# Batching the per-head norm over a whole set: four column-tiled matmuls into one PSUM bank, one inversion per set, and a broadcast of the inverse norms through DRAM

A Trainium2 kernel in raw Bass for eight cores, reviewed for correctness before it was run.

## The reference

~~~python
import numpy as np
import jax
import jax.numpy as jnp
def _softmax(x, axis=-1):
    return jax.nn.softmax(x, axis=axis)
def _gelu(x):
    return jax.nn.gelu(x, approximate=True)
def _silu(x):
    return jax.nn.silu(x)
def _sigmoid(x):
    return jax.nn.sigmoid(x)
def _layernorm(x, axis=-1, eps=1e-5):
    m = jnp.mean(x, axis=axis, keepdims=True)
    v = jnp.var(x, axis=axis, keepdims=True)
    return (x - m) / jnp.sqrt(v + eps)
def _scatter_add(tgt, idx, src, axis=0):
    return tgt.at[idx].add(src)
def _segment_sum(src, seg, n):
    return jax.ops.segment_sum(src, seg, n)
kernel_name = 'mk_sandwich_d1_jaxref_2048_504ff4'
def setup_inputs(seed: int = 0):
    np.random.seed(seed)
    _w = jnp.asarray
    def _L0_attn_setup():
        import jax, jax.numpy as jnp
        import numpy as np
        NUM_HEADS = 16
        def _l2_normalize_complex(z):
            n = jnp.sqrt(jnp.sum(jnp.abs(z) ** 2, axis=-1, keepdims=True))
            return z / n
        key = jax.random.key(seed)
        k1, k2, k3, k4 = jax.random.split(key, 4)
        B, S, D = (4, 4096, 2048)
        scale = 1.0 / np.sqrt(D)
        return {'x': jax.random.normal(k1, (B, S, D), dtype=jnp.float32), 'W_q': jax.random.normal(k2, (D, D), dtype=jnp.float32) * scale, 'W_kv': jax.random.normal(k3, (D, D), dtype=jnp.float32) * scale, 'W_o': jax.random.normal(k4, (D, D), dtype=jnp.float32) * scale}
    _L0_attn_in = _L0_attn_setup()
    def _L0_ffn_setup():
        import jax, jax.numpy as jnp
        import numpy as np
        K = 2
        SCALING = 16.0 / 16.0
        key = jax.random.key(seed)
        ks = jax.random.split(key, 7)
        B, T, D, O, E, R = (2, 4096, 2048, 2048, 8, 16)
        return {'x': jax.random.normal(ks[0], (B, T, D), dtype=jnp.float32), 'W': jax.random.normal(ks[1], (O, D), dtype=jnp.float32) * (1.0 / np.sqrt(D)), 'b': jax.random.normal(ks[2], (O,), dtype=jnp.float32) * 0.02, 'lora_A': jax.random.normal(ks[3], (E, R, D), dtype=jnp.float32) * (1.0 / np.sqrt(D)), 'lora_B': jax.random.normal(ks[4], (E, O, R), dtype=jnp.float32) * 0.02, 'gate_w': jax.random.normal(ks[5], (E, D), dtype=jnp.float32) * 0.02, 'gate_b': jax.random.normal(ks[6], (E,), dtype=jnp.float32) * 0.02}
    _L0_ffn_in = _L0_ffn_setup()
    _d = {
        "L0_attn_x": _L0_attn_in["x"],
        "L0_attn_W_q": _L0_attn_in["W_q"],
        "L0_attn_W_kv": _L0_attn_in["W_kv"],
        "L0_attn_W_o": _L0_attn_in["W_o"],
        "L0_ffn_W": _L0_ffn_in["W"],
        "L0_ffn_b": _L0_ffn_in["b"],
        "L0_ffn_lora_A": _L0_ffn_in["lora_A"],
        "L0_ffn_lora_B": _L0_ffn_in["lora_B"],
        "L0_ffn_gate_w": _L0_ffn_in["gate_w"],
        "L0_ffn_gate_b": _L0_ffn_in["gate_b"],
    }
    _x0 = _d["L0_attn_x"]
    _d["L0_attn_x"] = jax.random.normal(jax.random.fold_in(jax.random.key(seed), 1), (8, 2048, 2048), dtype=_x0.dtype)
    del _x0
    return _d
def reference(L0_attn_x, L0_attn_W_q, L0_attn_W_kv, L0_attn_W_o, L0_ffn_W, L0_ffn_b, L0_ffn_lora_A, L0_ffn_lora_B, L0_ffn_gate_w, L0_ffn_gate_b):
    def _L0_attn_ref(x, W_q, W_kv, W_o):
        import jax, jax.numpy as jnp
        import numpy as np
        NUM_HEADS = 16
        def _l2_normalize_complex(z):
            n = jnp.sqrt(jnp.sum(jnp.abs(z) ** 2, axis=-1, keepdims=True))
            return z / n
        B, S, D = x.shape
        H = NUM_HEADS
        hd = D // H
        q = (x @ W_q.T).reshape(B, S, H, hd)
        kv = (x @ W_kv.T).reshape(B, S, H, hd)
        qf = jnp.fft.fft(q, axis=-1)
        kvf = jnp.fft.fft(kv, axis=-1)
        qf = _l2_normalize_complex(qf)
        kvf = _l2_normalize_complex(kvf)
        kvf = jnp.cumsum(kvf, axis=1)
        qv = qf * kvf
        values_hat = jnp.fft.ifft(qv, axis=-1).real.astype(x.dtype)
        values_hat = values_hat.reshape(B, S, D)
        return values_hat @ W_o.T
    def _L0_ffn_ref(x, W, b, lora_A, lora_B, gate_w, gate_b):
        import jax, jax.numpy as jnp
        import numpy as np
        K = 2
        SCALING = 16.0 / 16.0
        orig_shape = x.shape
        D = orig_shape[-1]
        O = W.shape[0]
        x_flat = x.reshape(-1, D)
        base = x_flat @ W.T + b
        logits = x_flat @ gate_w.T + gate_b
        topk_logits, topk_idx = jax.lax.top_k(logits, K)
        gates = jax.nn.softmax(topk_logits, axis=-1)
        xA = jnp.einsum('nd,erd->ner', x_flat, lora_A)
        delta_all = jnp.einsum('ner,eor->neo', xA, lora_B)
        delta_topk = jnp.take_along_axis(delta_all, topk_idx[:, :, None], axis=1)
        lora_update = jnp.sum(delta_topk * gates[:, :, None], axis=1)
        out = base + SCALING * lora_update
        return out.reshape(*orig_shape[:-1], O)
    x = L0_attn_x
    x = x + _layernorm(_L0_attn_ref(_layernorm(x, axis=-1), L0_attn_W_q, L0_attn_W_kv, L0_attn_W_o), axis=-1)
    x = x + _layernorm(_L0_ffn_ref(_layernorm(x, axis=-1), L0_ffn_W, L0_ffn_b, L0_ffn_lora_A, L0_ffn_lora_B, L0_ffn_gate_w, L0_ffn_gate_b), axis=-1)
    return x
~~~

## The kernel before

This version passed the check below.

~~~python
import numpy as np
import ml_dtypes
import concourse.bass as bass
import concourse.mybir as mybir
from concourse.bass_utils import run_bass_kernel_spmd
F32 = mybir.dt.float32
BF16 = mybir.dt.bfloat16
AF = mybir.ActivationFunctionType
ALU = mybir.AluOpType
D = 2048
S = 2048
NT = 16
HD = 128
NCH = 16
NSET = 16
EPS = 1e-5
NCORES = 8
BF = ml_dtypes.bfloat16
def _host_consts():
    j = np.arange(HD)
    f = np.arange(64)
    ang = 2.0 * np.pi * (np.outer(f, j) % HD) / HD
    alt = np.where(j % 2 == 0, 1.0, -1.0)
    fwd = np.zeros((HD, HD))
    fwd[:64] = np.cos(ang) / 8.0
    fwd[64:] = -np.sin(ang) / 8.0
    fwd[0] = (1.0 + alt) / 16.0
    fwd[64] = (1.0 - alt) / 16.0
    inv = np.zeros((HD, HD))
    inv[:, :64] = np.cos(ang).T / 128.0
    inv[:, 64:] = -np.sin(ang).T / 128.0
    inv[:, 0] = (1.0 + alt) / 256.0
    inv[:, 64] = (1.0 - alt) / 256.0
    bones = np.zeros((HD, HD))
    bones[:64, :64] = 1.0
    bones[64:, 64:] = 1.0
    sgn = -np.ones((HD, 1), dtype=np.float32)
    sgn[0] = 1.0
    sgn[64] = 1.0
    return dict(phit=np.ascontiguousarray(fwd.T).astype(BF), psi=inv.astype(BF),
                bones=bones.astype(BF), ident=np.eye(HD).astype(BF), sgn=sgn)
class Lane:
    def __init__(self, nc, name):
        self.sem = nc.alloc_semaphore("s_" + name)
        self.name = name
        self.count = 0
        self.stream = []
        self.passed = {}
    def wait(self, *tokens):
        for tok in tokens:
            if tok is None:
                continue
            name, sem, val = tok
            if self.passed.get(name, 0) >= val:
                continue
            self.passed[name] = val
            self.stream.append(lambda e, s=sem, v=val: e.wait_ge(s, v))
    def do(self, fn):
        self.stream.append(fn)
    def mark(self, fn):
        self.count += 1
        self.stream.append(lambda e: fn(e).then_inc(self.sem, 1))
        return (self.name, self.sem, self.count)
    def drain(self):
        self.stream.append(lambda e: e.drain())
    def play(self, e):
        for fn in self.stream:
            fn(e)
class Landing:
    def __init__(self, nc, name):
        self.sem = nc.alloc_semaphore("d_" + name)
        self.name = name
        self.count = 0
    def start(self, lane, out, in_):
        self.count += 16
        lane.do(lambda e: e.dma_start(out, in_).then_inc(self.sem, 16))
        return (self.name, self.sem, self.count)
def build_nc():
    nc = bass.Bass("TRN2", target_bir_lowering=False,
                   dynamic_dma_scratch_size=16384)
    xt_d = nc.dram_tensor("xt", [4, 128, 8192], F32, kind="ExternalInput")
    x_d = nc.dram_tensor("x", [S, D], F32, kind="ExternalInput")
    wq_d = nc.dram_tensor("wq", [D, D], F32, kind="ExternalInput")
    wkv_d = nc.dram_tensor("wkv", [D, D], F32, kind="ExternalInput")
    wot_d = nc.dram_tensor("wot", [D, D], F32, kind="ExternalInput")
    wt_d = nc.dram_tensor("wt", [D, D], F32, kind="ExternalInput")
    agw_d = nc.dram_tensor("agw", [128, NCH * 136], F32, kind="ExternalInput")
    bbt_d = nc.dram_tensor("bbt", [128, D], F32, kind="ExternalInput")
    bias_d = nc.dram_tensor("bias", [128, D], F32, kind="ExternalInput")
    gb_d = nc.dram_tensor("gb", [128, 8], F32, kind="ExternalInput")
    phit_d = nc.dram_tensor("phit", [HD, HD], BF16, kind="ExternalInput")
    psi_d = nc.dram_tensor("psi", [HD, HD], BF16, kind="ExternalInput")
    bones_d = nc.dram_tensor("bones", [HD, HD], BF16, kind="ExternalInput")
    ident_d = nc.dram_tensor("ident", [HD, HD], BF16, kind="ExternalInput")
    sgn_d = nc.dram_tensor("sgn", [HD, 1], F32, kind="ExternalInput")
    x1s_d = nc.dram_tensor("x1s", [S, D], BF16, kind="Internal")
    wos_d = nc.dram_tensor("wos", [128, 4 * 8192], BF16, kind="Internal")
    out_d = nc.dram_tensor("out", [S, D], F32, kind="ExternalOutput")
    XT = nc.alloc_sbuf_tensor("XT", [128, 32768], BF16)
    VH = nc.alloc_sbuf_tensor("VH", [128, 32768], BF16)
    WK = nc.alloc_sbuf_tensor("WK", [128, 39936], BF16)
    XTF = XT.bitcast(F32)
    WKF = WK.bitcast(F32)
    PHIT = nc.alloc_sbuf_tensor("PHIT", [HD, HD], BF16)
    PSI = nc.alloc_sbuf_tensor("PSI", [HD, HD], BF16)
    BONES = nc.alloc_sbuf_tensor("BONES", [HD, HD], BF16)
    IDENT = nc.alloc_sbuf_tensor("IDENT", [HD, HD], BF16)
    SM = nc.alloc_sbuf_tensor("SM", [128, 176], F32)
    RAW = [WK[:, i * 2048:(i + 1) * 2048] for i in range(4)]
    WF = [WK[:, 8192 + i * 4096:8192 + (i + 1) * 4096] for i in range(3)]
    KT = WK[:, 20480:24576]
    QT = WK[:, 24576:28672]
    KT2 = VH[:, 10 * 2048:12 * 2048]
    KC = WK[:, 28672:32768]
    SQ2 = [WK[:, 32768 + i * 1536:32768 + i * 1536 + 1024] for i in range(2)]
    SQS = [WK[:, 33792 + i * 1536:33792 + i * 1536 + 512] for i in range(2)]
    LNT = [WKF[:, 17920 + i * 512:17920 + (i + 1) * 512] for i in range(2)]
    INV = [WK[:, 37888 + i * 512:37888 + (i + 1) * 512] for i in range(2)]
    T1A = VH[:, 14 * 2048:16 * 2048]
    T1B = WK[:, 0:4096]
    STG = [VH[:, 12 * 2048:13 * 2048], VH[:, 13 * 2048:14 * 2048]]
    AGW = WK[:, 28672:30848]
    BBT = WK[:, 30848:32896]
    X = [WK[:, 32896:34944], WK[:, 34944:36992]]
    XN = [WK[:, 36992:39040], WK[:, 26624:28672]]
    XAS = [WK[:, 39040 + i * 128:39040 + (i + 1) * 128] for i in range(2)]
    XAST = [WK[:, 39296 + i * 128:39296 + (i + 1) * 128] for i in range(2)]
    BIAS = XTF[:, 13312:15360]
    X1R = [XT[:, 8192 + i * 2048:8192 + (i + 1) * 2048] for i in range(3)]
    Y = [XTF[:, 7168 + i * 2048:7168 + (i + 1) * 2048] for i in range(3)]
    def wchunk(c, lo, hi):
        base = WK if c < 13 else XT
        off = c * 2048 if c < 13 else (c - 13) * 2048
        return base[:, off + lo:off + hi]
    SGN = SM[:, 0:1]
    EPSC = SM[:, 1:2]
    ZERO = SM[:, 2:3]
    SUM = [SM[:, 3 + i:4 + i] for i in range(2)]
    NMEAN = [SM[:, 5 + i:6 + i] for i in range(2)]
    ST = SM[:, 8:32]
    MV = SM[:, 32:34]
    LV = SM[:, 34:35]
    RS = SM[:, 35:36]
    NMR = SM[:, 36:37]
    ST3 = SM[:, 40:64]
    MV3 = SM[:, 64:66]
    LV3 = SM[:, 66:67]
    RS3 = SM[:, 67:68]
    GBB = SM[:, 72:80]
    LG = SM[:, 80:88]
    M8 = SM[:, 88:96]
    EX = SM[:, 96:104]
    W8 = SM[:, 104:112]
    ST8 = SM[:, 120:168]
    NM1 = SM[:, 112:113]
    GS = SM[:, 113:114]
    GR = SM[:, 114:115]
    PS = nc.alloc_psum_tensor("PS", [128, 4096], F32)
    PSB = PS.bitcast(BF16)
    def bank(b, lo=0, hi=512):
        return PS[:, b * 512 + lo:b * 512 + hi]
    pe = Lane(nc, "pe")
    act = Lane(nc, "act")
    dve = Lane(nc, "dve")
    pool = Lane(nc, "pool")
    sp = Lane(nc, "sp")
    l_const = [Landing(nc, "const%d" % i) for i in range(6)]
    t_phit = l_const[0].start(sp, PHIT[:, :], phit_d.ap())
    t_bones = l_const[1].start(sp, BONES[:, :], bones_d.ap())
    dve.do(lambda e: e.memset(ZERO, 0.0))
    t_eps = dve.mark(lambda e: e.memset(EPSC, EPS))
    act.wait(t_eps)
    act.do(lambda e: e.activation(LV, EPSC, AF.Ln))
    raw_jobs = [("w", 0, 0), ("w", 0, 1), ("w", 1, 0), ("w", 1, 1)]
    for s in range(2, NSET):
        raw_jobs += [("w", s, 0), ("w", s, 1)]
        raw_jobs += [("o", 2 * (s - 2), 0), ("o", 2 * (s - 2) + 1, 0)]
    raw_slot = {job: i % 4 for i, job in enumerate(raw_jobs)}
    l_raw = [Landing(nc, "raw%d" % i) for i in range(4)]
    raw_landed = {}
    raw_free = [None] * 4
    def raw_load(job):
        kind, s, a = job
        i = raw_slot[job]
        if kind == "w":
            src = wkv_d if s % 2 == 0 else wq_d
            h = 2 * (s // 2) + a
        else:
            src, h = wot_d, s
        pool.wait(raw_free[i])
        raw_landed[job] = l_raw[i].start(pool, RAW[i], src.ap()[h * 128:(h + 1) * 128, :])
    NPART = [8, 4, 8, 4]
    l_xt = [[Landing(nc, "xt%d_%d" % (b, k)) for k in range(NPART[b])] for b in range(4)]
    xt_landed = {}
    def xt_load(b):
        w = 8192 // NPART[b]
        xt_landed[b] = [
            l_xt[b][k].start(pool, XT[:, b * 8192 + k * w:b * 8192 + (k + 1) * w],
                             xt_d.ap()[b, :, k * w:(k + 1) * w])
            for k in range(NPART[b])]
    centered = {}
    ncent = [0]
    def center(job):
        i = raw_slot[job]
        k = ncent[0] % 2
        ncent[0] += 1
        act.wait(raw_landed[job])
        t_sum = act.mark(lambda e: e.activation(RAW[i], RAW[i], AF.Identity, accum_out=SUM[k]))
        dve.wait(t_sum)
        dve.do(lambda e: e.tensor_scalar_mul(NMEAN[k], SUM[k], -1.0 / D))
        dve.drain()
        centered[job] = dve.mark(lambda e: e.tensor_scalar(RAW[i], RAW[i], NMEAN[k], None, ALU.add))
    bank_free = [None] * 8
    nfold = [0]
    FIRST_FOLDS = [4, 5, 6, 7, 0, 1, 2, 3, 4, 5, 6, 7, 4, 5, 6, 7]
    FOLD = [4, 5, 6]
    def fold_bank():
        n = nfold[0]
        return FIRST_FOLDS[n] if n < 16 else FOLD[n % 3]
    wf_ready = [[] for _ in range(NSET)]
    wf_free = [None] * 3
    def fold_evac(b, t_mm, dst, src, lane):
        lane.wait(t_mm)
        if lane is act:
            tok = act.mark(lambda e: e.activation(dst, src, AF.Identity))
        else:
            tok = dve.mark(lambda e: e.tensor_copy(dst, src))
        bank_free[b] = tok
        nfold[0] += 1
        return tok
    def fold_w(job, g, lane=act):
        _, s, a = job
        i = raw_slot[job]
        b = fold_bank()
        pe.wait(t_phit, centered[job], bank_free[b])
        tok = None
        for k in range(4):
            c = 4 * g + k
            def mm(e, k=k, c=c):
                return e.matmul(bank(b, k * 128, (k + 1) * 128), RAW[i][:, c * 128:(c + 1) * 128],
                                PHIT[:, :], start=True, stop=True)
            if k == 3:
                tok = pe.mark(mm)
            else:
                pe.do(mm)
        if g == 3:
            raw_free[i] = tok
        src = bank(b).rearrange("p (c r f) -> p c r f", c=4, r=2)
        dst = WF[s % 3].rearrange("p (c r a f) -> p c r a f", c=16, r=2, a=2)[
            :, 4 * g:4 * g + 4, :, a, :]
        lane.wait(wf_free[s % 3])
        wf_ready[s].append(fold_evac(b, tok, dst, src, lane))
    l_stg = [[Landing(nc, "stg%d%d" % (i, r)) for r in range(2)] for i in range(2)]
    stg_out = [[None, None], [None, None]]
    stg_full = {}
    def fold_o(job, nn):
        h = job[1]
        i = raw_slot[job]
        b = fold_bank()
        pe.wait(t_psi, raw_landed[job], bank_free[b])
        tok = pe.mark(lambda e: e.matmul(bank(b), PSI[:, :], RAW[i][:, nn * 512:(nn + 1) * 512],
                                         start=True, stop=True))
        if nn == 3:
            raw_free[i] = tok
        act.wait(*stg_out[h % 2])
        stg_full.setdefault(h, []).append(
            fold_evac(b, tok, STG[h % 2][:, nn * 512:(nn + 1) * 512], bank(b), act))
    def store_o(h):
        p, a = h // 2, h % 2
        sp.wait(*stg_full[h])
        dst = wos_d.ap().rearrange("q (n c i) -> q n c i", n=4, c=16)
        src = STG[h % 2].rearrange("q (n i) -> q n i", n=4)
        for r in range(2):
            stg_out[h % 2][r] = l_stg[h % 2][r].start(
                sp, dst[a * 64:(a + 1) * 64, :, 2 * p + r, :], src[r * 64:(r + 1) * 64])
    slots = [(0, 0), (1, 0), (0, 1), (1, 1), (0, 2), (1, 2), (0, 3), (1, 3)]
    slots += [(s, b) for s in range(2, NSET) for b in range(4)]
    slot_done = {}
    evac_tok = {}
    sq_tok = {}
    norm_tok = [None, None]
    inv_free = [None, None]
    kt_free = [None]
    qt_free = [None]
    block_last = {}
    def project(i, order, fills):
        s, b = slots[i]
        bk = 2 * (i % 2)
        fills = sorted(fills, key=lambda f: f[0])
        pe.wait(*wf_ready[s])
        pe.wait(bank_free[bk], bank_free[bk + 1])
        for n, (r, c) in enumerate(order):
            if s < 2:
                pe.wait(xt_landed[b][c * NPART[b] // NCH])
            def mm_r(e, c=c, bk=bk, r=r):
                return e.matmul(bank(bk + r), WF[s % 3][:, c * 256 + r * 128:c * 256 + (r + 1) * 128],
                                XT[:, b * 8192 + c * 512:b * 8192 + (c + 1) * 512],
                                start=(c == 0), stop=(c == NCH - 1))
            if (r, c) == (1, NCH - 1):
                slot_done[i] = wf_free[s % 3] = block_last[b] = pe.mark(mm_r)
            else:
                pe.do(mm_r)
            while fills and fills[0][0] == n + 1:
                fills.pop(0)[1]()
    def spec(s):
        if s == 2:
            return KT2
        return KT if s % 2 == 0 else QT
    def evacuate(i):
        s, b = slots[i]
        dst = spec(s).rearrange("p (r t) -> p r t", r=2)[:, :, b * 512:(b + 1) * 512]
        bk = 2 * (i % 2)
        src = PS[:, bk * 512:(bk + 2) * 512].rearrange("p (r t) -> p r t", r=2)
        act.wait(slot_done[i])
        if s != 2:
            act.wait(kt_free[0] if s % 2 == 0 else qt_free[0])
        evac_tok[i] = act.mark(lambda e: e.activation(dst, src, AF.Identity))
        bank_free[bk] = bank_free[bk + 1] = evac_tok[i]
    def square(i):
        s, b = slots[i]
        src = spec(s).rearrange("p (r t) -> p r t", r=2)[:, :, b * 512:(b + 1) * 512]
        sq = SQ2[i % 2]
        dve.wait(evac_tok[i], norm_tok[i % 2])
        dve.do(lambda e: e.tensor_mul(sq.rearrange("p (r t) -> p r t", r=2), src, src))
        dve.drain()
        sq_tok[i] = dve.mark(lambda e: e.tensor_add(SQS[i % 2], sq[:, 0:512], sq[:, 512:1024]))
    def norm(i):
        b = 7
        pe.wait(t_bones, sq_tok[i], bank_free[b])
        norm_tok[i % 2] = pe.mark(lambda e: e.matmul(bank(b), BONES[:, :], SQS[i % 2],
                                                     start=True, stop=True))
    inv_tok = {}
    def invert(i):
        b = 7
        act.wait(norm_tok[i % 2])
        bank_free[b] = act.mark(lambda e: e.activation(LNT[i % 2], bank(b), AF.Ln))
        act.drain()
        act.wait(inv_free[i % 2])
        inv_tok[i] = act.mark(lambda e: e.activation(INV[i % 2], LNT[i % 2], AF.Exp, scale=-0.5))
    def normalize(i):
        s, b = slots[i]
        t = spec(s).rearrange("p (r t) -> p r t", r=2)[:, :, b * 512:(b + 1) * 512]
        inv = INV[i % 2][:, None, :].broadcast_to([128, 2, 512])
        dve.wait(inv_tok[i])
        inv_free[i % 2] = dve.mark(lambda e: e.tensor_mul(t, t, inv))
        dve.drain()
    vh_ready = {}
    def scan(p, r):
        zb = ZERO.broadcast_to([128, 2048])
        tok = dve.mark(lambda e: e.tensor_tensor_scan(
            KC[:, r * 2048:(r + 1) * 2048], spec(2 * p)[:, r * 2048:(r + 1) * 2048], zb, 0.0, ALU.add, ALU.add))
        if r == 1:
            dve.drain()
            kt_free[0] = tok
    def product(p, step):
        t1 = T1A if p < 7 else T1B
        lo, hi = t1[:, 0:2048], t1[:, 2048:4096]
        if step == 0:
            dve.do(lambda e: e.tensor_mul(t1, QT, KC))
            dve.drain()
        elif step == 1:
            dve.wait(t_sgn)
            if p == 6:
                for slot_pair in stg_out:
                    dve.wait(*slot_pair)
            dve.do(lambda e: e.tensor_scalar(hi, hi, SGN, None, ALU.mult))
            dve.drain()
            vh_ready[2 * p] = dve.mark(lambda e: e.tensor_add(VH[:, 2 * p * 2048:(2 * p + 1) * 2048], lo, hi))
            dve.drain()
        elif step == 2:
            dve.do(lambda e: e.tensor_mul(lo, QT[:, 0:2048], KC[:, 2048:4096]))
            qt_free[0] = dve.mark(lambda e: e.tensor_mul(hi, QT[:, 2048:4096], KC[:, 0:2048]))
            dve.drain()
        else:
            vh_ready[2 * p + 1] = dve.mark(
                lambda e: e.tensor_add(VH[:, (2 * p + 1) * 2048:(2 * p + 2) * 2048], lo, hi))
            dve.drain()
    pieces = []
    def queue_pieces(i):
        s, b = slots[i]
        if b == 3:
            p = s // 2
            if s % 2 == 0:
                pieces.extend([[(scan, p, 0)], [(scan, p, 1)]])
            else:
                pieces.extend([[(product, p, 0), (product, p, 1)], [(product, p, 2), (product, p, 3)]])
    def long_piece():
        if pieces:
            for fn, p, k in pieces.pop(0):
                fn(p, k)
    for job in raw_jobs[:4]:
        raw_load(job)
    for b in range(2):
        xt_load(b)
    first = raw_jobs[:4]
    center(first[0])
    for k, job in enumerate(first[:3]):
        center(first[k + 1])
        for g in range(4):
            fold_w(job, g, act if g % 2 == 0 else dve)
    raw_load(("w", 2, 0))
    xt_load(2)
    raw_load(("w", 2, 1))
    xt_load(3)
    sp.wait(xt_landed[3][-1])
    t_sgn = l_const[2].start(sp, SGN, sgn_d.ap())
    t_psi = l_const[3].start(sp, PSI[:, :], psi_d.ap())
    t_ident = l_const[4].start(sp, IDENT[:, :], ident_d.ap())
    t_gb = l_const[5].start(sp, GBB, gb_d.ap())
    def part(i, k, fills=()):
        b = slots[i][1]
        n = NCH // NPART[b]
        project(i, [(r, c) for c in range(k * n, (k + 1) * n) for r in range(2)], fills)
    def both(f):
        return act if f % 2 == 0 else dve
    for b in range(4):
        i0, i1 = 2 * b, 2 * b + 1
        n = NPART[b]
        lag = {0: 3, 3: 2}.get(b, 1)
        if b >= 1:
            evacuate(i0 - 1)
            square(i0 - 1)
        if b == 3:
            center(("w", 2, 1))
        for k in range(n):
            part(i0, k)
            if b == 2 and 2 <= k < 4:
                for g in (2 * k - 4, 2 * k - 3):
                    fold_w(("w", 2, 0), g, both(g))
                if k == 3:
                    raw_load(("w", 3, 0))
            if b == 0 and k == 0:
                for g in range(4):
                    fold_w(first[3], g, both(g))
            if b >= 1 and k == 0:
                norm(i0 - 2)
                invert(i0 - 2)
                normalize(i0 - 2)
            if k >= lag:
                part(i1, k - lag)
            if b >= 1 and k == n // 2 - 1:
                norm(i1 - 2)
                invert(i1 - 2)
                normalize(i1 - 2)
            if b == 3 and 2 <= k < 4:
                for g in (2 * k - 4, 2 * k - 3):
                    fold_w(("w", 2, 1), g, both(g))
                if k == 3:
                    raw_load(("w", 3, 1))
                    raw_load(("o", 0, 0))
                    raw_load(("o", 1, 0))
        evacuate(i0)
        square(i0)
        if b == 1:
            center(("w", 2, 0))
        for k in range(n - lag, n):
            part(i1, k)
        if b == 3:
            norm(i0)
            invert(i0)
            center(("w", 3, 0))
    whole = [(r, c) for r in range(2) for c in range(NCH)]
    for i, (s, b) in enumerate(slots):
        if s < 2:
            continue
        fold = cent = out_head = None
        if b < 2 and s + 1 < NSET:
            fold = ("w", s + 1, b)
        if b == 0 and s + 1 < NSET:
            cent = ("w", s + 1, 1)
        if b == 3 and s + 2 < NSET:
            cent = ("w", s + 2, 0)
        if b >= 2 and s <= 9:
            out_head = 2 * (s - 2) + b - 2
        fills = []
        if fold is not None:
            first = 14 if i == 8 else 4
            step = 5 if i == 8 else 8
            fills += [(first + step * g, lambda g=g: fold_w(fold, g)) for g in range(4)]
        if out_head is not None:
            fills += [(4 + 8 * nn, lambda nn=nn: fold_o(("o", out_head, 0), nn)) for nn in range(4)]
        if cent is not None:
            fills.append((16, lambda: center(cent)))
        evacuate(i - 1)
        square(i - 1)
        fills.append((24, lambda: (norm(i - 1), invert(i - 1))))
        normalize(i - 2)
        queue_pieces(i - 2)
        project(i, whole, fills)
        long_piece()
        if fold is not None and fold[1] + 1 < NSET:
            raw_load(("w", fold[1] + 1, fold[2]))
        if out_head is not None:
            store_o(out_head)
            if out_head + 2 < 16:
                raw_load(("o", out_head + 2, 0))
    last = len(slots) - 1
    evacuate(last)
    square(last)
    normalize(last - 1)
    l_wo = [Landing(nc, "wo%d" % i) for i in range(4)]
    wo_landed = []
    for pair in stg_out:
        sp.wait(*pair)
    for nn in range(4):
        sp.wait(block_last[nn])
        wo_landed.append(l_wo[nn].start(sp, XT[:, nn * 8192:(nn + 1) * 8192],
                                        wos_d.ap()[:, nn * 8192:(nn + 1) * 8192]))
    l_x = [Landing(nc, "x%d" % i) for i in range(2)]
    l_w = [Landing(nc, "w%d" % i) for i in range(16)]
    l_agw = Landing(nc, "agw")
    l_bbt = Landing(nc, "bbt")
    l_x1 = [Landing(nc, "x1s%d" % i) for i in range(2)]
    x_landed = {}
    x1_stored = {}
    w_landed = {}
    xn_tok = {}
    x1_tok = {}
    def x_load(t):
        if t >= 2:
            pool.wait(x1_stored[t - 2], xn_tok[t - 2])
        x_landed[t] = l_x[t % 2].start(pool, X[t % 2], x_d.ap()[t * 128:(t + 1) * 128, :])
    def w_load(c):
        w_landed[c] = l_w[c].start(pool, wchunk(c, 0, 2048), wt_d.ap()[c * 128:(c + 1) * 128, :])
    def ybank(t, nn):
        return 4 * (t % 2) + nn
    y_tok = {}
    def out_mm(t, nn, chunks):
        bk = ybank(t, nn)
        if chunks[0] == 0:
            pe.wait(bank_free[bk])
        pe.wait(wo_landed[nn])
        tok = None
        for c in chunks:
            pe.wait(vh_ready[c])
            def mm(e, c=c):
                return e.matmul(bank(bk), VH[:, c * 2048 + t * 128:c * 2048 + (t + 1) * 128],
                                XT[:, nn * 8192 + c * 512:nn * 8192 + (c + 1) * 512],
                                start=(c == 0), stop=(c == NCH - 1))
            if c == NCH - 1:
                tok = pe.mark(mm)
            else:
                pe.do(mm)
        if tok is not None:
            y_tok[(t, nn)] = tok
    def rstd(t_mv, var, lv, rs):
        act.wait(t_mv, t_eps)
        act.do(lambda e: e.activation(lv, var, AF.Ln, bias=EPSC))
        act.drain()
        return act.mark(lambda e: e.activation(rs, lv, AF.Exp, scale=-0.5))
    rs3_tok = [None]
    def attn_norm(t):
        for nn in range(4):
            dve.wait(y_tok[(t, nn)])
            dve.do(lambda e, nn=nn: e.bn_stats(ST[:, 6 * nn:6 * nn + 6], bank(ybank(t, nn))))
        dve.drain()
        t_rs = rstd(dve.mark(lambda e: e.bn_aggr(MV, ST)), MV[:, 1:2], LV, RS)
        x = X[t % 2]
        dve.wait(t_rs)
        dve.do(lambda e: e.scalar_tensor_tensor(NMR, MV[:, 0:1], -1.0, RS, ALU.mult, ALU.mult))
        dve.drain()
        dve.wait(x_landed[t])
        dve.do(lambda e: e.tensor_scalar(x, x, NMR, None, ALU.add))
        dve.drain()
        for half in range(2):
            b0 = ybank(t, 2 * half)
            tok = dve.mark(lambda e, b0=b0, half=half: e.scalar_tensor_tensor(
                x[:, half * 1024:(half + 1) * 1024], PS[:, b0 * 512:(b0 + 2) * 512], RS,
                x[:, half * 1024:(half + 1) * 1024], ALU.mult, ALU.add))
            bank_free[b0] = bank_free[b0 + 1] = tok
        x1_tok[t] = tok
        dve.drain()
        sp.wait(tok)
        x1_stored[t] = l_x1[t % 2].start(sp, x1s_d.ap()[t * 128:(t + 1) * 128, :], x)
    def next_norm(t):
        x = X[t % 2]
        for ch in range(4):
            dve.do(lambda e, ch=ch: e.bn_stats(ST3[:, 6 * ch:6 * ch + 6], x[:, ch * 512:(ch + 1) * 512]))
        dve.drain()
        t_rs3 = rstd(dve.mark(lambda e: e.bn_aggr(MV3, ST3)), MV3[:, 1:2], LV3, RS3)
        dve.wait(t_rs3, xnt_ready.get(t - 2))
        xn_tok[t] = dve.mark(lambda e: e.tensor_scalar(XN[t % 2], x, MV3[:, 0:1], RS3, ALU.subtract, ALU.mult))
        transpose_xn(t)
    xnt_ready = {}
    l_xnt = [Landing(nc, "xnt%d" % i) for i in range(2)]
    def transpose_xn(t):
        sp.wait(xn_tok[t])
        dst = VH.rearrange("p (c n) -> p c n", c=16)[:, :, t * 128:(t + 1) * 128]
        land = l_xnt[t % 2]
        land.count += 16
        sp.do(lambda e: e.dma_start_transpose(dst, XN[t % 2]).then_inc(land.sem, 16))
        xnt_ready[t] = (land.name, land.sem, land.count)
    l_bias = Landing(nc, "bias")
    l_x1r = [Landing(nc, "x1r%d" % i) for i in range(3)]
    l_out = [Landing(nc, "out%d" % i) for i in range(3)]
    x1r_landed = {}
    x1r_free = [None] * 3
    out_stored = [None] * 3
    def x1r_load(t):
        sp.wait(x1_stored[t], x1r_free[t % 3])
        x1r_landed[t] = l_x1r[t % 3].start(sp, X1R[t % 3], x1s_d.ap()[t * 128:(t + 1) * 128, :])
    early = list(range(14))
    late = [14, 15]
    every = list(range(16))
    out_mm(0, 0, early)
    norm(last)
    invert(last)
    normalize(last)
    queue_pieces(last)
    while pieces:
        long_piece()
    for t, nn in ((0, 1), (0, 2), (1, 0), (0, 3)):
        out_mm(t, nn, early)
    pool.wait(norm_tok[0], norm_tok[1], inv_tok[last])
    x_load(0)
    x_load(1)
    pool.wait(vh_ready[15])
    t_agw = l_agw.start(pool, AGW, agw_d.ap())
    t_bbt = l_bbt.start(pool, BBT, bbt_d.ap())
    for nn in range(4):
        out_mm(0, nn, late)
    attn_norm(0)
    next_norm(0)
    w_next = [0]
    for t in range(1, NT):
        if t == 1:
            out_mm(1, 0, late)
            out_mm(1, 1, every)
            out_mm(1, 2, every)
            out_mm(1, 3, every)
        else:
            for nn in range(4):
                out_mm(t, nn, every)
        if w_next[0] < 13:
            w_load(w_next[0])
            w_next[0] += 1
        if t == 15:
            pool.wait(y_tok[(15, 0)])
            for c in (13, 14, 15):
                w_load(c)
            sp.wait(y_tok[(15, 1)])
            for k in range(3):
                x1r_load(k)
            sp.wait(y_tok[(15, 3)])
            t_bias = l_bias.start(sp, BIAS, bias_d.ap())
        attn_norm(t)
        next_norm(t)
        if t + 1 < NT and t >= 1:
            x_load(t + 1)
    xat_ready = {}
    xat_mm = {}
    def lora_head(t):
        pe.wait(t_agw, xnt_ready[t], bank_free[6])
        tok = None
        for c in range(NCH):
            def mm(e, c=c):
                return e.matmul(bank(6, 0, 136), VH[:, c * 2048 + t * 128:c * 2048 + (t + 1) * 128],
                                AGW[:, c * 136:(c + 1) * 136], start=(c == 0), stop=(c == NCH - 1))
            if c == NCH - 1:
                tok = pe.mark(mm)
            else:
                pe.do(mm)
        dve.wait(tok, t_gb)
        dve.do(lambda e: e.tensor_add(LG, bank(6, 128, 136), GBB))
        dve.drain()
        dve.do(lambda e: e.max(M8, LG))
        dve.drain()
        t_m = dve.mark(lambda e: e.tensor_scalar_mul(NM1, M8[:, 0:1], -1.0))
        act.wait(t_m)
        t_ex = act.mark(lambda e: e.activation(EX, LG, AF.Exp, bias=NM1))
        dve.wait(t_ex)
        dve.do(lambda e: e.scalar_tensor_tensor(W8, LG, M8[:, 1:2], EX, ALU.is_ge, ALU.mult,
                                                accum_out=GS))
        dve.drain()
        dve.do(lambda e: e.reciprocal(GR, GS))
        dve.drain()
        dve.wait(xat_mm.get(t - 2))
        xas_tok[t] = bank_free[6] = dve.mark(lambda e: e.scalar_tensor_tensor(
            XAS[t % 2].rearrange("p (a b) -> p a b", a=8),
            bank(6, 0, 128).rearrange("p (a b) -> p a b", a=8), GR,
            W8[:, :, None].broadcast_to([128, 8, 16]), ALU.mult, ALU.mult))
    xas_tok = {}
    lora_done = {}
    def lora_turn(t):
        pe.wait(xas_tok[t], bank_free[7], t_ident)
        xat_mm[t] = pe.mark(lambda e: e.transpose(PSB[:, 7 * 1024:7 * 1024 + 128], XAS[t % 2], IDENT[:, :]))
        act.wait(xat_mm[t], lora_done.get(t - 2))
        xat_ready[t] = bank_free[7] = act.mark(
            lambda e: e.activation(XAST[t % 2], PSB[:, 7 * 1024:7 * 1024 + 128], AF.Identity))
    f_tok = {}
    def fbank(t, nn):
        return 2 * ((2 * t + nn // 2) % 3) + nn % 2
    def ffn_mm(t, nn, chunks):
        bk = fbank(t, nn)
        pe.wait(xnt_ready[t])
        if chunks[0] == 0:
            pe.wait(bank_free[bk])
        for c in chunks:
            pe.wait(w_landed[c])
            pe.do(lambda e, c=c: e.matmul(
                bank(bk), VH[:, c * 2048 + t * 128:c * 2048 + (t + 1) * 128],
                wchunk(c, nn * 512, (nn + 1) * 512), start=(c == 0), stop=False))
    def lora_mm(t, nn):
        bk = fbank(t, nn)
        pe.wait(xat_ready[t], t_bbt)
        f_tok[(t, nn)] = pe.mark(lambda e: e.matmul(
            bank(bk), XAST[t % 2], BBT[:, nn * 512:(nn + 1) * 512], start=False, stop=True))
        lora_done[t] = f_tok[(t, nn)]
    def ffn_half(t, half):
        b0 = fbank(t, 2 * half)
        y = Y[t % 3][:, half * 1024:(half + 1) * 1024]
        dve.wait(f_tok[(t, 2 * half)], f_tok[(t, 2 * half + 1)], t_bias, out_stored[t % 3])
        tok = dve.mark(lambda e: e.tensor_add(y, PS[:, b0 * 512:(b0 + 2) * 512],
                                              BIAS[:, half * 1024:(half + 1) * 1024]))
        bank_free[b0] = bank_free[b0 + 1] = tok
        dve.drain()
        st, w = (ST, 512) if t < NT - 1 else (ST8, 256)
        for k in range(1024 // w):
            ch = half * (1024 // w) + k
            dve.do(lambda e, k=k, ch=ch: e.bn_stats(st[:, 6 * ch:6 * ch + 6], y[:, k * w:(k + 1) * w]))
    def ffn_norm(t):
        y, x1 = Y[t % 3], X1R[t % 3]
        dve.drain()
        t_rs = rstd(dve.mark(lambda e: e.bn_aggr(MV, ST)), MV[:, 1:2], LV, RS)
        dve.wait(t_rs)
        dve.do(lambda e: e.scalar_tensor_tensor(NMR, MV[:, 0:1], -1.0, RS, ALU.mult, ALU.mult))
        dve.drain()
        dve.wait(x1r_landed[t])
        dve.do(lambda e: e.tensor_scalar(x1, x1, NMR, None, ALU.add))
        dve.drain()
        x1r_free[t % 3] = tok = dve.mark(
            lambda e: e.scalar_tensor_tensor(y, y, RS, x1, ALU.mult, ALU.add))
        sp.wait(tok)
        out_stored[t % 3] = l_out[t % 3].start(sp, out_d.ap()[t * 128:(t + 1) * 128, :], y)
    def last_quarter(t):
        toks = []
        for h, bk in enumerate((fbank(t, 3), 6)):
            lo = 3 * 512 + h * 256
            pe.wait(bank_free[bk])
            for c in every:
                pe.do(lambda e, c=c, bk=bk, lo=lo: e.matmul(
                    bank(bk, 0, 256), VH[:, c * 2048 + t * 128:c * 2048 + (t + 1) * 128],
                    wchunk(c, lo, lo + 256), start=(c == 0), stop=False))
            toks.append(pe.mark(lambda e, bk=bk, lo=lo: e.matmul(
                bank(bk, 0, 256), XAST[t % 2], BBT[:, lo:lo + 256], start=False, stop=True)))
        return toks
    def last_tile_end(t, toks):
        y, x1 = Y[t % 3], X1R[t % 3]
        arrivals = [(f_tok[(t, 2)], bank(fbank(t, 2)), 1024, 1536),
                    (toks[0], bank(fbank(t, 3), 0, 256), 1536, 1792),
                    (toks[1], bank(6, 0, 256), 1792, 2048)]
        for tok, src, lo, hi in arrivals:
            dve.wait(tok)
            dve.do(lambda e, src=src, lo=lo, hi=hi: e.tensor_add(y[:, lo:hi], src, BIAS[:, lo:hi]))
            dve.drain()
            for k in range(lo // 256, hi // 256):
                dve.do(lambda e, k=k: e.bn_stats(ST8[:, 6 * k:6 * k + 6], y[:, k * 256:(k + 1) * 256]))
        dve.drain()
        t_rs = rstd(dve.mark(lambda e: e.bn_aggr(MV, ST8)), MV[:, 1:2], LV, RS)
        dve.wait(t_rs)
        t_nmr = dve.mark(lambda e: e.scalar_tensor_tensor(NMR, MV[:, 0:1], -1.0, RS, ALU.mult, ALU.mult))
        dve.drain()
        dve.wait(x1r_landed[t])
        act.wait(t_nmr, x1r_landed[t])
        parts = [(0, 512), (512, 1024), (1024, 1536), (1536, 1792), (1792, 2048)]
        dve.do(lambda e: e.tensor_scalar(x1[:, 0:512], x1[:, 0:512], NMR, None, ALU.add))
        dve.drain()
        for n, (lo, hi) in enumerate(parts):
            if n > 0:
                dve.wait(act.mark(lambda e, lo=lo, hi=hi: e.activation(
                    x1[:, lo:hi], x1[:, lo:hi], AF.Identity, bias=NMR)))
            tok = dve.mark(lambda e, lo=lo, hi=hi: e.scalar_tensor_tensor(
                y[:, lo:hi], y[:, lo:hi], RS, x1[:, lo:hi], ALU.mult, ALU.add))
            sp.wait(tok)
            final.append(l_fin[n].start(sp, out_d.ap()[t * 128:(t + 1) * 128, lo:hi], y[:, lo:hi]))
    final = []
    l_fin = [Landing(nc, "fin%d" % i) for i in range(5)]
    ffn_mm(0, 0, every[:13])
    ffn_mm(0, 1, every[:13])
    lora_head(0)
    ffn_mm(0, 2, every[:13])
    ffn_mm(0, 3, every[:13])
    for nn in range(4):
        ffn_mm(0, nn, every[13:])
    lora_head(1)
    lora_turn(0)
    ffn_mm(1, 0, every[:8])
    for nn in range(4):
        lora_mm(0, nn)
    ffn_half(0, 0)
    ffn_half(0, 1)
    ffn_mm(1, 0, every[8:])
    lora_turn(1)
    ffn_norm(0)
    x1r_load(3)
    for t in range(1, NT):
        for nn in range(4):
            if t == 1:
                if nn == 0:
                    ffn_mm(1, 1, every)
                if nn > 1:
                    ffn_mm(1, nn, every)
            elif t == NT - 1 and nn == 3:
                toks = last_quarter(t)
                continue
            else:
                ffn_mm(t, nn, every)
            lora_mm(t, nn)
            if nn == 1:
                ffn_half(t, 0)
                if t + 1 < NT:
                    lora_head(t + 1)
        if t + 1 < NT:
            ffn_half(t, 1)
            lora_turn(t + 1)
            ffn_norm(t)
            if t + 3 < NT:
                x1r_load(t + 3)
        else:
            last_tile_end(t, toks)
    sp.wait(*out_stored, *final)
    with nc.Block("main") as blk:
        @blk.sync
        def _(e):
            sp.play(e)
        @blk.gpsimd
        def _(e):
            pool.play(e)
        @blk.scalar
        def _(e):
            act.play(e)
        @blk.vector
        def _(e):
            dve.play(e)
        @blk.tensor
        def _(e):
            pe.play(e)
    return nc
_cached = {}
def _get_nc():
    if "nc" not in _cached:
        _cached["nc"] = build_nc()
    return _cached["nc"]
def make_in_maps(inputs):
    cs = _host_consts()
    W_q = np.asarray(inputs["L0_attn_W_q"], dtype=np.float32)
    W_kv = np.asarray(inputs["L0_attn_W_kv"], dtype=np.float32)
    W_o = np.asarray(inputs["L0_attn_W_o"], dtype=np.float32)
    W = np.asarray(inputs["L0_ffn_W"], dtype=np.float32)
    b = np.asarray(inputs["L0_ffn_b"], dtype=np.float32)
    lA = np.asarray(inputs["L0_ffn_lora_A"], dtype=np.float32)
    lB = np.asarray(inputs["L0_ffn_lora_B"], dtype=np.float32)
    gw = np.asarray(inputs["L0_ffn_gate_w"], dtype=np.float32)
    gb = np.asarray(inputs["L0_ffn_gate_b"], dtype=np.float32)
    x = np.asarray(inputs["L0_attn_x"], dtype=np.float32)
    wot = np.ascontiguousarray(W_o.T)
    wt = np.ascontiguousarray(W.T)
    A_allT = lA.reshape(128, D).T
    comb = np.concatenate([A_allT.reshape(NCH, 128, 128),
                           gw.T.reshape(NCH, 128, 8)], axis=2)
    agw = np.ascontiguousarray(comb.transpose(1, 0, 2)).reshape(128, NCH * 136)
    bbt = np.ascontiguousarray(lB.transpose(0, 2, 1)).reshape(128, D)
    bias = np.ascontiguousarray(np.broadcast_to(b[None, :], (128, D)))
    gbb = np.ascontiguousarray(np.broadcast_to(gb[None, :], (128, 8)))
    shared = dict(wq=np.ascontiguousarray(W_q), wkv=np.ascontiguousarray(W_kv),
                  wot=wot, wt=wt, agw=agw, bbt=bbt, bias=bias, gb=gbb, **cs)
    in_maps = []
    for core in range(NCORES):
        m = dict(shared)
        m["x"] = np.ascontiguousarray(x[core])
        m["xt"] = np.ascontiguousarray(
            x[core].reshape(4, 512, NCH, 128).transpose(0, 3, 2, 1)).reshape(4, 128, 8192)
        in_maps.append(m)
    return in_maps
def kernel(**inputs):
    nc = _get_nc()
    in_maps = make_in_maps(inputs)
    res = run_bass_kernel_spmd(nc, in_maps, core_ids=list(range(NCORES)))
    out = np.stack([np.asarray(r["out"], dtype=np.float32)
                    for r in res.results], axis=0)
    return out
~~~

## The change

The old code ran one norm matmul, one Ln/Exp pair and one multiply for every 512-token slot. The new code collects the squared sums of all four slots of a set in `SQS` and reduces them with four 32-column matmuls into the four quadrants of bank 7. It then inverts the whole bank with a single Ln and Exp. The compact result goes to `inv_d` and is read back by two broadcast DMAs into `INVB`, so that one `tensor_mul` normalizes the whole set. The freed time also lets tile 1's early output matmuls run ahead on all four banks.

~~~diff
--- before.py
+++ after.py
@@ -94,8 +94,9 @@
     ident_d = nc.dram_tensor("ident", [HD, HD], BF16, kind="ExternalInput")
     sgn_d = nc.dram_tensor("sgn", [HD, 1], F32, kind="ExternalInput")
     x1s_d = nc.dram_tensor("x1s", [S, D], BF16, kind="Internal")
     wos_d = nc.dram_tensor("wos", [128, 4 * 8192], BF16, kind="Internal")
+    inv_d = nc.dram_tensor("invs", [NSET, 128, 512], BF16, kind="Internal")
     out_d = nc.dram_tensor("out", [S, D], F32, kind="ExternalOutput")
     XT = nc.alloc_sbuf_tensor("XT", [128, 32768], BF16)
     VH = nc.alloc_sbuf_tensor("VH", [128, 32768], BF16)
     WK = nc.alloc_sbuf_tensor("WK", [128, 39936], BF16)
@@ -111,12 +112,13 @@
     KT = WK[:, 20480:24576]
     QT = WK[:, 24576:28672]
     KT2 = VH[:, 10 * 2048:12 * 2048]
     KC = WK[:, 28672:32768]
-    SQ2 = [WK[:, 32768 + i * 1536:32768 + i * 1536 + 1024] for i in range(2)]
-    SQS = [WK[:, 33792 + i * 1536:33792 + i * 1536 + 512] for i in range(2)]
-    LNT = [WKF[:, 17920 + i * 512:17920 + (i + 1) * 512] for i in range(2)]
-    INV = [WK[:, 37888 + i * 512:37888 + (i + 1) * 512] for i in range(2)]
+    SQ2 = WK[:, 32768:33792]
+    LNT = WKF[:, 17920:18432]
+    SQS = [VH[:, 4 * 2048:5 * 2048], WK[:, 33792:35840]]
+    INVP = [VH[:, 7 * 2048:7 * 2048 + 512], WK[:, 39424:39936]]
+    INVB = [VH[:, 6 * 2048:7 * 2048], WK[:, 37376:39424]]
     T1A = VH[:, 14 * 2048:16 * 2048]
     T1B = WK[:, 0:4096]
     STG = [VH[:, 12 * 2048:13 * 2048], VH[:, 13 * 2048:14 * 2048]]
     AGW = WK[:, 28672:30848]
@@ -315,35 +317,53 @@
         if s != 2:
             act.wait(kt_free[0] if s % 2 == 0 else qt_free[0])
         evac_tok[i] = act.mark(lambda e: e.activation(dst, src, AF.Identity))
         bank_free[bk] = bank_free[bk + 1] = evac_tok[i]
+    def own(s):
+        return 0 if s == 0 else 1
     def square(i):
         s, b = slots[i]
         src = spec(s).rearrange("p (r t) -> p r t", r=2)[:, :, b * 512:(b + 1) * 512]
-        sq = SQ2[i % 2]
-        dve.wait(evac_tok[i], norm_tok[i % 2])
-        dve.do(lambda e: e.tensor_mul(sq.rearrange("p (r t) -> p r t", r=2), src, src))
-        dve.drain()
-        sq_tok[i] = dve.mark(lambda e: e.tensor_add(SQS[i % 2], sq[:, 0:512], sq[:, 512:1024]))
-    def norm(i):
-        b = 7
-        pe.wait(t_bones, sq_tok[i], bank_free[b])
-        norm_tok[i % 2] = pe.mark(lambda e: e.matmul(bank(b), BONES[:, :], SQS[i % 2],
-                                                     start=True, stop=True))
+        dve.wait(evac_tok[i], norm_tok[own(s)])
+        dve.do(lambda e: e.tensor_mul(SQ2.rearrange("p (r t) -> p r t", r=2), src, src))
+        dve.drain()
+        sq_tok[i] = dve.mark(lambda e: e.tensor_add(SQS[own(s)][:, b * 512:(b + 1) * 512],
+                                                    SQ2[:, 0:512], SQ2[:, 512:1024]))
+    def last_slots(s):
+        return [i for i, (q, _) in enumerate(slots) if q == s]
+    def norm(s):
+        pe.wait(t_bones, bank_free[7], *[sq_tok[i] for i in last_slots(s)])
+        for b in range(4):
+            def mm(e, b=b):
+                return e.matmul(PS[32 * b:32 * b + 32, 7 * 512:8 * 512], BONES[:, 48:80],
+                                SQS[own(s)][:, b * 512:(b + 1) * 512], start=True, stop=True,
+                                tile_position=(0, 32 * b))
+            if b == 3:
+                norm_tok[own(s)] = pe.mark(mm)
+            else:
+                pe.do(mm)
     inv_tok = {}
-    def invert(i):
-        b = 7
-        act.wait(norm_tok[i % 2])
-        bank_free[b] = act.mark(lambda e: e.activation(LNT[i % 2], bank(b), AF.Ln))
+    l_inv = Landing(nc, "inv")
+    inv_landed = {}
+    def invert(s):
+        act.wait(norm_tok[own(s)])
+        bank_free[7] = act.mark(lambda e: e.activation(LNT, bank(7), AF.Ln))
         act.drain()
-        act.wait(inv_free[i % 2])
-        inv_tok[i] = act.mark(lambda e: e.activation(INV[i % 2], LNT[i % 2], AF.Exp, scale=-0.5))
-    def normalize(i):
-        s, b = slots[i]
-        t = spec(s).rearrange("p (r t) -> p r t", r=2)[:, :, b * 512:(b + 1) * 512]
-        inv = INV[i % 2][:, None, :].broadcast_to([128, 2, 512])
-        dve.wait(inv_tok[i])
-        inv_free[i % 2] = dve.mark(lambda e: e.tensor_mul(t, t, inv))
+        act.wait(inv_landed.get(s - 1) if s > 1 else None)
+        inv_tok[s] = act.mark(lambda e: e.activation(INVP[own(s)], LNT, AF.Exp, scale=-0.5))
+        sp.wait(inv_tok[s])
+        sp.wait(l_inv.start(sp, inv_d.ap()[s], INVP[own(s)]))
+        sp.wait(inv_free[own(s)])
+        rows = inv_d.ap()[s].rearrange("(b a r) n -> a r b n", b=4, a=2)
+        for a in range(2):
+            inv_landed[s] = l_inv.start(
+                sp, INVB[own(s)][64 * a:64 * a + 64, :].rearrange("p (b n) -> p b n", b=4),
+                rows[a, 0:1].broadcast_to([64, 4, 512]))
+    def normalize(s):
+        t = spec(s).rearrange("p (r t) -> p r t", r=2)
+        inv = INVB[own(s)][:, None, :].broadcast_to([128, 2, 2048])
+        dve.wait(inv_landed[s])
+        inv_free[own(s)] = dve.mark(lambda e: e.tensor_mul(t, t, inv))
         dve.drain()
     vh_ready = {}
     def scan(p, r):
         zb = ZERO.broadcast_to([128, 2048])
@@ -375,16 +395,14 @@
             vh_ready[2 * p + 1] = dve.mark(
                 lambda e: e.tensor_add(VH[:, (2 * p + 1) * 2048:(2 * p + 2) * 2048], lo, hi))
             dve.drain()
     pieces = []
-    def queue_pieces(i):
-        s, b = slots[i]
-        if b == 3:
-            p = s // 2
-            if s % 2 == 0:
-                pieces.extend([[(scan, p, 0)], [(scan, p, 1)]])
-            else:
-                pieces.extend([[(product, p, 0), (product, p, 1)], [(product, p, 2), (product, p, 3)]])
+    def queue_pieces(s):
+        p = s // 2
+        if s % 2 == 0:
+            pieces.extend([[(scan, p, 0)], [(scan, p, 1)]])
+        else:
+            pieces.extend([[(product, p, 0), (product, p, 1)], [(product, p, 2), (product, p, 3)]])
     def long_piece():
         if pieces:
             for fn, p, k in pieces.pop(0):
                 fn(p, k)
@@ -431,18 +449,10 @@
                     raw_load(("w", 3, 0))
             if b == 0 and k == 0:
                 for g in range(4):
                     fold_w(first[3], g, both(g))
-            if b >= 1 and k == 0:
-                norm(i0 - 2)
-                invert(i0 - 2)
-                normalize(i0 - 2)
             if k >= lag:
                 part(i1, k - lag)
-            if b >= 1 and k == n // 2 - 1:
-                norm(i1 - 2)
-                invert(i1 - 2)
-                normalize(i1 - 2)
             if b == 3 and 2 <= k < 4:
                 for g in (2 * k - 4, 2 * k - 3):
                     fold_w(("w", 2, 1), g, both(g))
                 if k == 3:
@@ -455,10 +465,10 @@
             center(("w", 2, 0))
         for k in range(n - lag, n):
             part(i1, k)
         if b == 3:
-            norm(i0)
-            invert(i0)
+            norm(0)
+            invert(0)
             center(("w", 3, 0))
     whole = [(r, c) for r in range(2) for c in range(NCH)]
     for i, (s, b) in enumerate(slots):
         if s < 2:
@@ -482,12 +492,17 @@
         if cent is not None:
             fills.append((16, lambda: center(cent)))
         evacuate(i - 1)
         square(i - 1)
-        fills.append((24, lambda: (norm(i - 1), invert(i - 1))))
-        normalize(i - 2)
-        queue_pieces(i - 2)
+        if b == 0:
+            fills.append((14, lambda: (norm(s - 1), invert(s - 1))))
         project(i, whole, fills)
+        if i == 8:
+            normalize(0)
+            queue_pieces(0)
+        if b == 1:
+            normalize(s - 1)
+            queue_pieces(s - 1)
         long_piece()
         if fold is not None and fold[1] + 1 < NSET:
             raw_load(("w", fold[1] + 1, fold[2]))
         if out_head is not None:
@@ -496,17 +511,18 @@
                 raw_load(("o", out_head + 2, 0))
     last = len(slots) - 1
     evacuate(last)
     square(last)
-    normalize(last - 1)
     l_wo = [Landing(nc, "wo%d" % i) for i in range(4)]
     wo_landed = []
     for pair in stg_out:
         sp.wait(*pair)
-    for nn in range(4):
+    def wo_load(nn):
         sp.wait(block_last[nn])
         wo_landed.append(l_wo[nn].start(sp, XT[:, nn * 8192:(nn + 1) * 8192],
                                         wos_d.ap()[:, nn * 8192:(nn + 1) * 8192]))
+    for nn in range(3):
+        wo_load(nn)
     l_x = [Landing(nc, "x%d" % i) for i in range(2)]
     l_w = [Landing(nc, "w%d" % i) for i in range(16)]
     l_agw = Landing(nc, "agw")
     l_bbt = Landing(nc, "bbt")
@@ -602,17 +618,18 @@
     early = list(range(14))
     late = [14, 15]
     every = list(range(16))
     out_mm(0, 0, early)
-    norm(last)
-    invert(last)
-    normalize(last)
-    queue_pieces(last)
+    norm(NSET - 1)
+    invert(NSET - 1)
+    wo_load(3)
+    normalize(NSET - 1)
+    queue_pieces(NSET - 1)
     while pieces:
         long_piece()
-    for t, nn in ((0, 1), (0, 2), (1, 0), (0, 3)):
+    for t, nn in ((0, 1), (0, 2), (1, 0), (1, 1), (1, 2), (0, 3), (1, 3)):
         out_mm(t, nn, early)
-    pool.wait(norm_tok[0], norm_tok[1], inv_tok[last])
+    pool.wait(norm_tok[1], inv_tok[NSET - 1])
     x_load(0)
     x_load(1)
     pool.wait(vh_ready[15])
     t_agw = l_agw.start(pool, AGW, agw_d.ap())
@@ -623,12 +640,10 @@
     next_norm(0)
     w_next = [0]
     for t in range(1, NT):
         if t == 1:
-            out_mm(1, 0, late)
-            out_mm(1, 1, every)
-            out_mm(1, 2, every)
-            out_mm(1, 3, every)
+            for nn in range(4):
+                out_mm(1, nn, late)
         else:
             for nn in range(4):
                 out_mm(t, nn, every)
         if w_next[0] < 13:
~~~

## The check

The check is the build for the chip, then a run in the instruction-level simulator with its race detector on. The run must end, and the outputs must be finite and agree with the reference within bounds. The ways it can end:

A. it passes
B. a data race: two accesses to the same memory (SBUF, PSUM or DRAM) that nothing orders, a PSUM bank conflict among them
C. a semaphore race: a wait that different increments can meet, or an increment or clear that is not ordered with a wait and can change what the wait sees
D. deadlock or hang: instructions wait on each other for ever, whether the build finds the cycle, the simulator stops, or the run times out
E. NaN or inf turns up in an output or on the way
F. wrong values: finite, but they differ from the reference by more than the check allows
G. a read of memory that was never written or still holds another tile's data, or an access out of bounds
H. the build refuses the kernel: no space, an operand or instruction that the hardware rules do not allow, or a check of the builder such as low-precision accumulation
I. the chip stops the program with an error

## The review, before the run

**Semaphore `d_inv`, the riskiest place.** One Landing, `l_inv`, serves every store and both loads of every set. Each set adds 48: store 16, load a=0 16, load a=1 16.
- Set 0: SP waits for 16 after the store, then issues the two loads together. `inv_landed[0]` is the value 48, and DVE waits for it in `normalize(0)`.
- Set 1: the store is released by `sp.wait(inv_tok[1])`. ACT reaches that Exp through `act.wait(inv_landed.get(s - 1) if s > 1 else None)`, which for s = 1 waits for nothing.
- `norm(1)` needs only `sq_tok[1,3,5,7]` and `bank_free[7]`, which is Ln(0). `inv_free[1]` is still None. SP does not wait for the set 0 loads before it issues store 1.
- On DVE, `normalize(0)` stands after `project(8)`. Its fills run `invert(1)` at 14 and `center` at 16. DVE's part of that center waits for ACT's `t_sum`, which follows Exp(1). DVE therefore reaches its wait for 48 only after store 1 has been released.
- The wait can be met by store 0 + load a=0 + store 1 = 48, with load a=1 still in flight. The Trainium skill's DMA page warns of this: completions are not FIFO per issuing engine, and two DMAs in flight on one semaphore can fill each other's count.
- For s ≥ 2 the hole is closed. ACT waits for `inv_landed[s-1]` before Exp(s). The last three squares behind `norm(s)` also follow `normalize(s-1)` on DVE.

The older Landings keep one DMA in flight per semaphore; `l_stg` even has one per half. Here the two loads share one, although a wait for their total alone would be sound.

**Same-engine reuse.** `SQ2` and `LNT` are now single. `square(0)` ends with a `tensor_add` that reads `SQ2`, and `square(1)` overwrites it with no drain between. Exp(0) reads `LNT` and Ln(1) overwrites it likewise. These are write-after-read on in-order engines. The read-after-write pairs keep their drains. This is a second, smaller doubt.

**Safe, memory.**
- `SQS[1]`: `dve.wait(evac_tok[i], norm_tok[own(s)])` sees `norm(s-1)`, which is emitted one slot earlier.
- `INVP[1]` is rewritten only after `inv_landed[s-1]`, which implies that its store finished. `INVB[1]` is guarded by `sp.wait(inv_free[own(s)])`.
- WK offsets: SQ2 32768–33792, SQS 33792–35840, LNT 35840–36864, INVB 37376–39424, INVP 39424–39936. They are disjoint and end exactly at WK's end.
- VH 4, 6 and 7 serve set 0 only and are overwritten by products 2 and 3, much later on DVE.
- `x_load(0/1)` over SQ2, SQS and LNT is held by `norm_tok[1]` and `inv_tok[NSET - 1]`. XN[0] over INVB follows on the same DVE.
- DRAM: each set has its own `inv_d` slice, and SP waits for the store before the loads.

**Safe, layout and PSUM.** `BONES[:, 48:80]` gives 16 columns for head 0 and 16 for head 1, so the row is 32b + 16a + r. `rows[a, 0:1]` picks 32b + 16a, and its destination is partitions 64a..64a+63, columns 512b. All 128 rows of bank 7 are written before Ln. Each `start=True` covers its own quadrant, and the tile column matches the output partition. All tensors in the DRAM trip are BF16, so HWDGE does no cast.

**Safe, order and hang.** `scan(2,1)` is emitted at slot 22 and KT is next evacuated at slot 25. `product(0)` releases QT at slot 11, before its use at 13. Tile 1's early matmul in bank 7 waits for Ln(15). `wo_load(3)` is appended fourth, so its index is right. No cycle was found between SP, ACT, DVE and PE.

**Numerics.** The arithmetic and precision are the old ones.

Least trusted: the missing wait at s = 1 on the shared `l_inv`.

A 31%, B 14%, C 45%, D 2%, E 1%, F 2%, G 1%, H 3%, I 1%
Forecast: C.

## The result

The version failed with a data race.

~~~text
RaceCondition: Single-core race (core 0)
WRITE(WK) without proper synchronization with prior op READ(WK) which is DVE instruction #20, but this WRITE is only synchronized with DVE instructions through #19.
Prior Instruction I-1557 : DVE TensorTensor out=[dt.bfloat16@VH_set+8192:[[32768, 128], [1, 512]]] in=[dt.bfloat16@WK_set+32768:[[39936, 128], [1, 512]], dt.bfloat16@WK_set+33280:[[39936, 128], [1, 512]]] op=AluOpType.add  update:S[s_dve]++1
Current Instruction I-1559 : DVE TensorTensor out=[dt.bfloat16@WK_set+32768:[[39936, 128], [1, 1024]]] in=[dt.bfloat16@WK_set+24576:[[39936, 128], [2048, 2], [1, 512]], dt.bfloat16@WK_set+24576:[[39936, 128], [2048, 2], [1, 512]]] op=AluOpType.mult 
~~~

## The repair

A later version passed the same check. Against the failing version:

~~~diff
--- before.py
+++ after.py
@@ -328,6 +328,7 @@
         dve.drain()
         sq_tok[i] = dve.mark(lambda e: e.tensor_add(SQS[own(s)][:, b * 512:(b + 1) * 512],
                                                     SQ2[:, 0:512], SQ2[:, 512:1024]))
+        dve.drain()
     def last_slots(s):
         return [i for i, (q, _) in enumerate(slots) if q == s]
     def norm(s):
@@ -342,7 +343,8 @@
             else:
                 pe.do(mm)
     inv_tok = {}
-    l_inv = Landing(nc, "inv")
+    l_inv_out = [Landing(nc, "inv_out%d" % i) for i in range(2)]
+    l_inv = [Landing(nc, "inv%d" % i) for i in range(2)]
     inv_landed = {}
     def invert(s):
         act.wait(norm_tok[own(s)])
@@ -351,11 +353,11 @@
         act.wait(inv_landed.get(s - 1) if s > 1 else None)
         inv_tok[s] = act.mark(lambda e: e.activation(INVP[own(s)], LNT, AF.Exp, scale=-0.5))
         sp.wait(inv_tok[s])
-        sp.wait(l_inv.start(sp, inv_d.ap()[s], INVP[own(s)]))
+        sp.wait(l_inv_out[own(s)].start(sp, inv_d.ap()[s], INVP[own(s)]))
         sp.wait(inv_free[own(s)])
         rows = inv_d.ap()[s].rearrange("(b a r) n -> a r b n", b=4, a=2)
         for a in range(2):
-            inv_landed[s] = l_inv.start(
+            inv_landed[s] = l_inv[own(s)].start(
                 sp, INVB[own(s)][64 * a:64 * a + 64, :].rearrange("p (b n) -> p b n", b=4),
                 rows[a, 0:1].broadcast_to([64, 4, 512]))
     def normalize(s):
~~~

## Which parts matter

Each of these was run through the same check:

- only the part of the repair at lines 331 to 331 (from `def last_slots(s):`) of the failing version: failed with a semaphore race ("SemaphoreRace: DVE (I-1618) waits for semaphore $143 d_inv >= 48, which can be met by SP (I-53) (incremented it to 16), SP (I-55) (incremented it to 32), SP (I-56) (incremented it to 48) and also by SP (I-53) (incremented it to 16), SP (I-56) (incremented it to 48), SP (I-58) (incremented it to 64): on hardware the wait may pass after either.")
- the repair without its part at lines 331 to 331 (from `def last_slots(s):`) of the failing version: failed with a data race, as before

## Why

**The fault.** The change replaces the two `SQ2` buffers with one, `SQ2 = WK[:, 32768:33792]`. It adds no ordering between the last reader of one slot and the first writer of the next.
- `square` ends with the marked `tensor_add` that reads `SQ2[:, 0:512], SQ2[:, 512:1024]`, and nothing follows it.
- The next call opens with `dve.wait(evac_tok[i], norm_tok[own(s)])` and then a `tensor_mul` that writes all of `SQ2`.

**The two instructions.**
- The prior op reads WK+32768 and WK+33280 and writes VH+8192. That is the start of `SQS[0]`, block b = 0, so it is the add of `square(0)`.
- The current op reads WK+24576 with step 2048, which is `QT` block 0, and writes 1024 elements at WK+32768. That is the `tensor_mul` of `square(1)`, since slot 1 is (1, 0).

Between the two calls only `part(i1, k)` and `evacuate(1)` are emitted, and these are PE and ACT work. DVE gets no drain there.

**The numbers.** DVE work up to that point, leaving drains out:
- two memsets;
- four `center` calls of two ops each, 8;
- odd-numbered folds: two for each of three jobs, then two for `first[3]`, 8.

That makes 18. The multiply of `square(0)` is #19 and its add is #20. The drain inside `square(0)` stands between them, so it covers #19 and not #20. This matches "only synchronized with DVE instructions through #19".

The waits in `square(1)` do not help. `evac_tok[1]` is an ACT token that does not depend on the add, and `norm_tok[1]` is still None.

**Why the old version was clean.** Slots i and i+1 used different `SQ2` buffers. Before slot i+2 came back to the first one, the drain inside `square(i+1)` had already covered the add of slot i. Merging the buffers removed that distance.

**The repair.** The `dve.drain()` added after the add removes the data race. It puts a drain between the read and the write of `SQ2` in the next `square`. A drain waits for the engine to go fully idle, as the Trainium skill's page "PSUM — Partial Sum Buffer" states, so this is real ordering. The run without that line failed with the data race as before.

The `l_inv_out` and `l_inv[own(s)]` lines have nothing to do with this race. They remove a second fault, which the drain-only run exposed: `d_inv >= 48` can also be met by SP I-53, I-56 and I-58. These fit the store of set 0, its second load and the store of set 1, with the first load still in flight.

In the repair the stores count on `l_inv_out`. `l_inv[0]` receives only the two loads of set 0, so its 32 needs both. On `l_inv[1]`, `sp.wait(inv_free[own(s)])` keeps the loads of one set from starting before the previous set was consumed. That cures the ambiguous wait. The shown runs make both parts necessary for a pass.

**Not settled.** A wait on the previous `sq_tok`, or two `SQ2` buffers as before, should also order the pair; not run. The runs do not show how many later `square` pairs would also be reported. They do not show either whether the data race comes first because it stands earlier in the program.

## On a chip

Harm on a chip from the data race is not shown. The Trainium skill's page "VectorE: DVE Perf Modes" measures stale data for a same-engine read after a write with no semaphore, but gives no measurement for a write after a read, which is the case here. If the later multiply did overtake the add's reads, `SQS` would hold wrong sums.

## The review in hindsight

The review named the exact pair: "`square(0)` ends with a `tensor_add` that reads `SQ2`, and `square(1)` overwrites it with no drain between." It then set it aside with "These are write-after-read on in-order engines", called it "a second, smaller doubt", gave B 14% and chose C. The unchecked assumption was that in-order issue is enough order for the check.

The kernel hints otherwise. In `product`, step 1 ends with an add that reads `lo` and `hi`, then `dve.drain()`, before step 2 overwrites them. The drain after step 3 does the same for the next use of `t1`. The old `SQ2[i % 2]` also always had a drain between a reader and the next writer. Placing the two doubts in code order might have helped too: `square(1)` is emitted in the prologue, long before `normalize(0)`.

The semaphore fault was real and well traced, as the drain-only run shows. The tool's example leaves the first load in flight where the review left the second, but the mechanism is the same.

The other half of the same-engine doubt was wrong. Ln(1) waits for `norm(1)`, which waits for `sq_tok[7]`, which waits for `evac_tok[7]`. That ACT count comes after Exp(0), so `LNT` was already ordered.

## What to carry to other kernels

When a change merges two rotating buffers into one, find what ordered the last reader before the next writer, and check that the order survives at distance one. This check reported an unordered write after a read on the same engine as a race, so look for a drain between the two or a wait chain that covers the read. When several suspicions survive, note their program order too before choosing which is reported, although these runs do not show that the earlier one comes first. Also give DMAs that can be in flight together a semaphore each, unless the wait needs the full total of all of them.
